# A change to a kernel

A Trainium2 kernel in raw Bass. Each change is traced through the code before it is run; then its result is given, and at the end why.

## The inputs

From the reference program:

~~~python
kernel_name = 'mk_lm_tower_d1_tok_ids512_r4_daef56'
~~~

The reference program's inputs, by name, type and shape:

~~~text
x: int32 [16, 256]
fside_BS_position: float32 [16, 256]
L0_tok_embeddings: float32 [3072, 128]
L0_tok_centers: float32 [3072]
L0_tok_log_variances: float32 [3072]
L0_attn_W_DQ: float32 [128, 64]
L0_attn_W_UQ: float32 [64, 256]
L0_attn_W_QR: float32 [64, 256]
L0_attn_W_DKV: float32 [128, 128]
L0_attn_W_UK: float32 [128, 64]
L0_attn_W_UV: float32 [128, 128]
L0_attn_W_KR: float32 [128, 64]
L0_attn_W_VR: float32 [128, 512]
L0_attn_W_O: float32 [512, 128]
L0_attn_q_ln_w: float32 [64]
L0_attn_kv_ln_w: float32 [128]
L0_attn_q_head_norm_w: float32 [64]
L0_attn_k_head_norm_w: float32 [64]
L0_ffn_w1: float32 [64, 128, 256]
L0_ffn_b1: float32 [64, 256]
L0_ffn_w2: float32 [64, 256, 128]
L0_ffn_b2: float32 [64, 128]
L0_ffn_router_w: float32 [128, 64]
L0_ffn_router_b: float32 [64]
~~~

## The kernel

This version passes the check below. Parts that the changes do not touch are left out, as marked.

~~~python
from contextlib import ExitStack
import numpy as np
import concourse.bass as bass
from concourse import mybir
F32 = mybir.dt.float32
F32R = mybir.dt.float32r
I32 = mybir.dt.int32
ACT = mybir.ActivationFunctionType
ALU = mybir.AluOpType
AX = mybir.AxisListType
P = 128
BATCH, SEQ, DIM = 16, 256, 128
TOKENS = BATCH * SEQ
TILES = TOKENS // P
# ... lines 15 to 18 left out
HEADS, KV, HD, DN, DR = 8, 2, 64, 32, 32
GROUP = HEADS // KV
LQ, LKV = 64, 128
EXPERTS, HIDDEN, ACTIVE = 64, 256, 42
# ... lines 23 to 27 left out
GT = 512
GROUPS = 4
SWEEP_TOKENS = GROUPS * GT
SWEEPS = TOKENS // SWEEP_TOKENS
WRING = 4
# ... lines 33 to 37 left out
SPILL = BLOCKS * SLOTS
ROWS = SPILL + TOKENS
QUAD = 4
# ... lines 41 to 45 left out
NH = HEADS + KV
def after(eng, sem, value):
    if not isinstance(value, int) or value > 0:
        eng.wait_ge(sem, value)
# ... lines 50 to 60 left out
    def link(instruction):
        mark(instruction)
        settle()
# ... lines 64 to 72 left out
def in_range(t, n):
    return not isinstance(t, int) or 0 <= t < n
def lm_tower(nc, tok, pos, emb, centers, logvar, w_dq, w_uq, w_qr, w_dkv, w_uk, w_uv, w_kr, w_vr, w_o,
# ... lines 76 to 78 left out
    mixed_rows = nc.dram_tensor("mixed_rows", [SPILL, DIM], F32, kind="Internal").ap()
    with ExitStack() as whole:
        scattered = whole.enter_context(nc.semaphore("scattered"))
        rows_back = [whole.enter_context(nc.semaphore(f"rows_back{q}")) for q in range(TILES // QUAD)]
        def keep(name, shape, dt=F32):
            return whole.enter_context(nc.sbuf_tensor(name, shape, dt))
        h = keep("h", [P, TILES, DIM])
        ident = keep("ident", [P, P])
        ones_row = keep("ones_row", [1, P])
        mv = keep("mv", [P, TILES, 2])
        rstd = keep("rstd", [P, TILES])
        ones = keep("ones", [P, P])
        with ExitStack() as attention:
# ... lines 92 to 108 left out
            causal = part("causal", [P, P])
            wsum = part("wsum", [P, TILES])
            rsum = part("rsum", [P, TILES])
            source = part("source", [P, TILES], I32)
            mixed = part("mixed", [P, HRING, QUAD, DIM])
            stored = [attention.enter_context(nc.semaphore(f"mixed_stored{k}")) for k in range(HRING)]
            w_loaded = attention.enter_context(nc.semaphore("w_loaded"))
# ... lines 116 to 126 left out
            with ExitStack() as mid:
                qk = mid.enter_context(nc.sbuf_tensor("qk", [P, TILES, NH, HD], F32))
                v_all = mid.enter_context(nc.sbuf_tensor("v_all", [P, TILES, KV * HD], F32))
                rms = mid.enter_context(nc.sbuf_tensor("rms", [P, TILES, NH], F32))
                qkn = mid.enter_context(nc.sbuf_tensor("qkn", [P, 2, NH, HD], F32))
                v_s = mid.enter_context(nc.sbuf_tensor("v_s", [P, 2, 2, KV * HD], F32))
                q_t = mid.enter_context(nc.sbuf_tensor("q_t", [P, 2, GROUP, P], F32))
                k_t = mid.enter_context(nc.sbuf_tensor("k_t", [P, 2, SEQ], F32))
                neg_max = mid.enter_context(nc.sbuf_tensor("neg_max", [P, 4, HEADS], F32))
# ... lines 136 to 148 stand in the diff
            comb_t = last.enter_context(nc.sbuf_tensor("comb_t", [EXPERTS, TOKENS], F32))
            f = expert_buffers(nc, last)
            loader = ExpertLoads(f, comb_rows, w1, b1, w2, b2_rev)
            b1_t = last.enter_context(nc.sbuf_tensor("b1_t", [P, HIDDEN // P, EXPERTS], F32))
            act_out = last.enter_context(nc.sbuf_tensor("act_out", [P, 2, HIDDEN // P, GT], F32))
            scaled = last.enter_context(nc.sbuf_tensor("scaled", [P, WRING, HIDDEN // P, GT], F32))
            block = last.enter_context(nc.Block(name="route_experts"))
# ... lines 156 to 158 left out
def load_attention(sp, w, loaded, w_dq, w_uq, w_qr, w_dkv, w_uk, w_uv, w_kr, w_vr, w_o, q_ln, kv_ln, q_hn, k_hn,
                   rope_cos, rope_sin):
    def load(to, source):
        sp.dma_start(to, source).then_inc(loaded, 16)
        issued.append(to)
    issued = []
    half = DR // 2
# ... lines 166 to 185 left out
    for c in range(2):
        at = slice(c * half, (c + 1) * half)
# ... lines 188 to 190 left out
def embed_buffers(nc, ctx):
    def sb(name, shape):
        return ctx.enter_context(nc.sbuf_tensor(name, shape, F32))
# ... lines 194 to 198 left out
def embed_by_block(nc, tok, pos, centers, logvar, emb, e, ident, ones, ones_row, causal, npos, wsum, rsum, source, flag,
                   by_slot, mixed, mixed_rows, stored, scattered, load_weights):
    QUADS = TILES // QUAD
    LOADS = SLOT_TILES // QUAD
    table = e["table"]
    with ExitStack() as ctx:
        def sb(name, shape, dt=F32):
            return ctx.enter_context(nc.sbuf_tensor("b_" + name, shape, dt))
        def sem(name):
            handle = ctx.enter_context(nc.semaphore("b_" + name))
            numbers.append(handle.num)
            return handle
# ... lines 211 to 234 left out
        slot = sb("slot", [P, TILES])
        dest = sb("dest", [P, TILES], I32)
        square = sb("square", [P, 2, QUAD, P])
# ... lines 238 to 273 left out
        squared = sem("squared")
# ... lines 275 to 289 left out
        block = ctx.enter_context(nc.Block(name="by_block"))
# ... lines 291 to 294 left out
        def _(sp):
# ... lines 296 to 302 left out
            sp.dma_start(by_slot[0:SPILL, :].rearrange("(s p) d -> p s d", p=P),
                         zeros[:].unsqueeze(1).broadcast_to([P, SLOT_TILES, P])).then_inc(cleared, 16)
# ... lines 305 to 310 left out
            for i in range(LOADS):
                at = slice(i * QUAD * P, (i + 1) * QUAD * P)
                sp.dma_start(gauss_s[:, i * QUAD:(i + 1) * QUAD, :],
                             by_slot[at, :].rearrange("(s p) d -> p s d", p=P)).then_inc(slots_in[i], 16)
# ... lines 315 to 321 left out
        def _(pool):
            pool.memset(ident[:], 0.0).then_inc(consts, 1)
# ... lines 324 to 489 left out
        def _(pe):
# ... lines 491 to 493 left out
            pe.transpose(ps_a[:, TILES:2 * TILES], abs_rows[:], ident[0:TILES, 0:TILES]).then_inc(pos_turned, 1)
            def gather(q):
                pe.wait_ge(found_block, q + 1)
                if q >= 2:
                    pe.wait_ge(z_ready, q - 1)
                for k in range(QUAD):
                    t = q * QUAD + k
                    last = pe.matmul(of_tile(q, k), is_block[:, t * P:(t + 1) * P],
                                     blocks[:].rearrange("b a j -> b (a j)"), start=True, stop=True)
                last.then_inc(gathered, 1)
# ... lines 504 to 539 left out
def embed_general(nc, e, h, ident, npos, wsum_out, rsum_out, source, mixed_rows, stored, flag_of, spent):
    RING = 4
    PC = CHUNKS // PARTS
    cent, neg_prec, table = (e[k] for k in ("cent", "neg_prec", "table"))
    with ExitStack() as ctx:
        def sb(name, shape, dt=F32):
            return ctx.enter_context(nc.sbuf_tensor("g_" + name, shape, dt))
        def sem(name):
            return ctx.enter_context(nc.semaphore("g_" + name))
# ... lines 549 to 559 left out
        squared = sem("squared")
# ... lines 561 to 570 left out
        block = ctx.enter_context(nc.Block(name="g_embed"))
# ... lines 572 to 577 left out
        def _(act):
            def square(t, r):
                if in_range(t, TILES):
                    after(act, chosen, t - (RING - 1))
                    act.activation(z[:, r, :], cent[:], ACT.Square, bias=npos[:, bass.ds(t, 1)]).then_inc(squared, 1)
# ... lines 583 to 596 left out
            def body(act):
# ... lines 598 to 602 left out
                act.dma_start(mixed_rows[0:TOKENS, :].rearrange("(t p) d -> p t d", p=P), h[:]).then_inc(rows_out, 16)
# ... lines 604 to 606 left out
        def _(pool):
            def step(t, r):
                pool.wait_ge(squared, t + 1)
# ... lines 610 to 652 left out
        def _(pe):
            def turn(t, r, k):
                if in_range(t, TILES):
                    pe.wait_ge(chosen, t + 1)
                    after(pe, copied, (t - 1) * PARTS + (k + 1))
                    for c in range(PC):
                        at = (k * PC + c) * P
# ... lines 660 to 672 left out
                    turn(t, r, k)
                    multiply(t - 1, (r - 1) % 2, k)
            def body(pe):
                repeat(pe, step, TILES, RING)
# ... lines 677 to 683 stand in the diff
    half = DR // 2
    K_NOPE, V_AT = slice(0, KV * DN), slice(KV * DN, KV * (DN + HD))
    W_RES = slice(C_KR, C_COLS)
    RES_COLS = C_COLS - C_KR
    KR_AT, RES_AT = slice(0, KV * DR), slice(KV * DR, RES_COLS)
    KV_COLS = KV * (DN + HD)
    SS_KV, SS_Q = 2 * P, 2 * P + QUAD
    with ExitStack() as ctx:
        def sb(name, shape, dt=F32):
            return ctx.enter_context(nc.sbuf_tensor("p_" + name, shape, dt))
        def sem(name):
            return signals.enter_context(nc.semaphore("p_" + name))
# ... lines 696 to 715 left out
        turned_cos = sb("turned_cos", [P, 2, NH, DR])
        turned_sin = sb("turned_sin", [P, 2, NH, DR])
        sq = sb("sq", [P, 4, NH, HD])
        hs = sb("hs", [P, 2, QUAD, NH])
# ... lines 720 to 743 left out
        roped = sem("roped")
        squared = sem("squared")
        head_sums = sem("head_sums")
        hs_ready = sem("hs_ready")
# ... lines 748 to 762 stand in the diff
                dve.wait_ge(head_sums, (q + 1) * QUAD)
                dve.scalar_tensor_tensor(out=hs[:, b, :, 0:HEADS], in0=hs[:, b, :, 0:HEADS], scalar=1.0 / HD,
                                         in1=eps_q[:, b].unsqueeze(2).broadcast_to([P, QUAD, HEADS]),
                                         op0=ALU.mult, op1=ALU.add)
                dve.tensor_scalar(hs[:, b, :, HEADS:NH], hs[:, b, :, HEADS:NH], 1.0 / HD, RMS_EPS, ALU.mult,
                                  ALU.add).then_inc(hs_ready, 1)
        def head_rms(dve, q):
            if in_range(q, QUADS):
                dve.wait_ge(h_rooted, q + 1)
                dve.reciprocal(rms[:, q * QUAD:(q + 1) * QUAD, :], h_root[:]).then_inc(rms_ready, 1)
        @block.gpsimd
# ... lines 774 to 800 stand in the diff
                if in_range(q, QUADS):
                    act.wait_ge(var_ready, q + 1)
                    act.activation(x_root[:, q % 2], var_eps[:, q % 2], ACT.Sqrt).then_inc(x_rooted, 1)
            def norm_x(q):
                if in_range(q, QUADS):
                    act.wait_ge(ln_ready, q + 1)
                    after(act, x_turned, q)
                    for k in range(QUAD):
                        last = act.activation(xn[:, k, :], h[:, q * QUAD + k, :], ACT.Identity,
                                              scale=rstd[:, q % 2, k:k + 1], bias=shift[:, q % 2, k:k + 1])
                    last.then_inc(x_normed, 1)
            def copy_x(q):
                if in_range(q, QUADS):
                    act.wait_ge(x_turned, q + 1)
                    act.activation(x_t[:, q % 2], ps_xkv[:], ACT.Copy).then_inc(x_copied, 1)
# ... lines 816 to 823 left out
            def root_kv(q):
                if in_range(q, QUADS):
                    act.wait_ge(kv_mean_ready, q + 1)
                    act.activation(kv_root[:], kv_mean[:], ACT.Sqrt).then_inc(kv_rooted, 1)
            def copy_tile(n):
                if in_range(n, TILES):
# ... lines 830 to 837 left out
                    act.activation(qk[:, t, HEADS:NH, DN:HD], k_rope, ACT.Copy)
                    act.activation(v_all[:, t, :], ps_rkv[:, b, RES_COLS:RES_COLS + KV_COLS][:, V_AT], ACT.Copy,
                                   scale=rms_of).then_inc(tile_copied, 1)
            act.activation(warm[:], wsum[:, 0:1], ACT.Sqrt)
            root_x(0)
# ... lines 843 to 860 stand in the diff
            def statistics(q):
                if in_range(q, QUADS):
                    b, at = q % 2, slice(q * QUAD, (q + 1) * QUAD)
                    dve.wait_ge(rows_back[q], 16 * QUAD)
                    for k in range(QUAD):
                        last = dve.bn_stats(stats[:, k, :], h[:, q * QUAD + k, :])
                    link(last)
                    for k in range(QUAD):
                        last = dve.bn_aggr(mean_var[:, b, k, :], stats[:, k, :])
                    link(last)
                    dve.tensor_tensor(var_eps[:, b], mean_var[:, b, :, 1], eps_w[:, at], ALU.add
                                      ).then_inc(var_ready, 1)
            def deviations(q):
                if in_range(q, QUADS):
                    b = q % 2
                    dve.wait_ge(x_rooted, q + 1)
                    link(dve.reciprocal(rstd[:, b], x_root[:, b]))
                    dve.scalar_tensor_tensor(out=shift[:, b], in0=mean_var[:, b, :, 0], scalar=-1.0, in1=rstd[:, b],
                                             op0=ALU.mult, op1=ALU.mult).then_inc(ln_ready, 1)
            def latent_means(q):
                if in_range(q, QUADS):
                    after(dve, hs_ready, q - 1)
                    dve.wait_ge(ss_ready, q + 1)
                    dve.tensor_scalar(eps_q[:, q % 2], ps_cqs[:, SS_Q:SS_Q + QUAD], RMS_EPS / LQ, RMS_EPS * RMS_EPS,
                                      ALU.mult, ALU.add)
                    dve.tensor_scalar(kv_mean[:], ps_cqs[:, SS_KV:SS_KV + QUAD], 1.0 / LKV, RMS_EPS, ALU.mult, ALU.add
                                      ).then_inc(kv_mean_ready, 1)
            def latent_rms(q):
# ... lines 889 to 910 stand in the diff
                for g in range(2):
                    mark(dve.memset(halves[g * LQ:(g + 1) * LQ, k:k + 1], float(g == k)))
            dve.wait_ge(w_loaded, 16 * LOADS_OF_ATTENTION)
            dve.tensor_scalar(w["q"][:], w["q_in"][:], w["qln"][:, 0:1], None, ALU.mult)
            dve.tensor_scalar(w["kv"][:], w["kv_in"][:], w["kvln"][:, 0:1], None, ALU.mult)
            dve.scalar_tensor_tensor(out=w["k_scale"][:], in0=w["hn"][:, 0:1], scalar=float(HD) ** -0.5,
                                     in1=w["hn"][:, 1:2], op0=ALU.mult, op1=ALU.mult)
            dve.wait_ge(vr_turned, 1)
            dve.tensor_copy(vr_t[:].rearrange("p j d -> p (j d)"), ps_q[:, 0, :]).then_inc(vr_copied, 1)
            dve.wait_ge(m_ready, 1)
            dve.tensor_copy(w["latent"][:, C_RES:C_COLS], ps_rkv[:, 0, 0:DIM]).then_inc(w_ready, 1)
            statistics(0)
# ... lines 923 to 944 stand in the diff
            pe.wait_ge(w_loaded, 16 * LOADS_OF_ATTENTION)
            for j in range(GROUP):
                last = pe.transpose(ps_q[:, 0, j * P:(j + 1) * P], w["vr_in"][:, j].rearrange("k g d -> k (g d)"),
                                    ident[:])
# ... lines 949 to 979 left out
            def pair(n):
                if in_range(n, TILES):
# ... lines 982 to 991 left out
                    for m in range(2):
                        k, slot = ORDER[(n + m) % QUAD], (n + m) % SLOTS_OF
                        at = slice(k * P, (k + 1) * P)
# ... lines 995 to 999 left out
            for s in range(QUADS + 1):
                first = (s - 1) * QUAD
                pair(first)
                latents(s)
                pair(first + 2)
                sums(s)
# ... lines 1006 to 1020 stand in the diff
        def sb(name, shape, dt=F32):
            return ctx.enter_context(nc.sbuf_tensor(name, shape, dt))
        def sem(name):
            return signals.enter_context(nc.semaphore(name))
# ... lines 1025 to 1027 left out
        stats = sb("a_stats", [P, 6])
        mv_ring = sb("a_mv_ring", [P, 4, 2])
        warm = sb("a_warm", [P, 1])
        ps_qy = ctx.enter_context(nc.psum_tensor("ps_qy", [P, GROUP, P], F32))
# ... lines 1032 to 1037 stand in the diff
        k_copied = sem("k_copied")
        scored = sem("scored")
        masked = sem("masked")
        max_ready = sem("max_ready")
# ... lines 1042 to 1050 left out
        y_added = sem("y_added")
# ... lines 1052 to 1066 left out
        def _(act):
# ... lines 1068 to 1087 left out
            def copy_mv(u):
                if in_range(u, UNITS):
                    act.wait_ge(mv_ready, u + 4)
                    act.activation(mv[:, bass.ds(u, 4), :], mv_ring[:], ACT.Copy).then_inc(mv_copied, 1)
# ... lines 1092 to 1107 left out
        def _(pool):
            def norm_qk(u, r):
                if in_range(u, UNITS):
                    after(pool, q_turned, u - 1)
                    pool.tensor_tensor(qkn[:, r % 2], qk[:, u], rms[:, bass.ds(u, 1), :]
                                       .rearrange("p a n -> p (a n)").unsqueeze(2).broadcast_to([P, NH, HD]),
                                       ALU.mult).then_inc(qk_normed, 1)
            def copy_v(u, r):
                if in_range(u, UNITS):
                    q, s = r % 2, r // 2 % 2
                    after(pool, mixed, u - 2 - q)
                    pool.tensor_copy(v_s[:, s, q, :], v_all[:, u, :]).then_inc(v_ready, 1)
            def norm_p(u, r):
                if in_range(u, UNITS):
                    keys = (r % 2 + 1) * P
                    pool.wait_ge(rinv_ready, u + 1)
                    pool.tensor_tensor(sm[:, r, :, 0:keys], sm[:, r, :, 0:keys],
                                       rinv[:, r, :].unsqueeze(2).broadcast_to([P, HEADS, keys]), ALU.mult
                                       ).then_inc(p_normed, 1)
            def step(u, r):
# ... lines 1128 to 1133 stand in the diff
            def copy_q(u, r):
                if in_range(u, UNITS):
                    dve.wait_ge(q_turned, u + 1)
                    dve.tensor_copy(q_t[:, r % 2], ps_qy[:]).then_inc(q_copied, 1)
# ... lines 1138 to 1141 left out
            def add_y(u):
                if in_range(u, UNITS):
                    dve.wait_ge(y_ready, u + 1)
                    dve.tensor_tensor(h[:, u, :], h[:, u, :], ps_qy[:, 0, :], ALU.add).then_inc(y_added, 1)
# ... lines 1146 to 1163 left out
            def invert(u, r):
                if in_range(u, UNITS):
                    dve.wait_ge(exp_done, u + 1)
                    dve.reciprocal(rinv[:, r, :], rowsum[:, r, :]).then_inc(rinv_ready, 1)
            def statistics(u, slot):
                if in_range(u, UNITS):
                    hold(dve, y_added, u + 1)
                    if not isinstance(u, int) or u > 0:
                        hold(dve, mv_ready, u)
                    dve.bn_stats(stats[:], h[:, u, :]).then_inc(stats_ready, 1)
                    if slot == 0:
                        after(dve, mv_copied, u // 4)
                    hold(dve, stats_ready, u + 1)
                    dve.bn_aggr(mv_ring[:, slot, :], stats[:]).then_inc(mv_ready, 1)
# ... lines 1178 to 1192 left out
        def _(pe):
# ... lines 1194 to 1216 left out
            def turn_k(u, r):
                if in_range(u, UNITS):
                    pe.wait_ge(qk_normed, u + 1)
# ... lines 1220 to 1223 left out
            def mix(u, r):
                if in_range(u, UNITS):
# ... lines 1226 to 1232 left out
                    for k in range(q + 1):
                        for g in range(KV):
                            at = slice(g * HD, (g + 1) * HD)
# ... lines 1236 to 1239 left out
            def score(u, r):
                if in_range(u, UNITS):
# ... lines 1242 to 1245 left out
                    for n in (n for pair in range(GROUP) for n in (pair, pair + GROUP)):
                        at = slice(n // GROUP * HD, (n // GROUP + 1) * HD)
# ... lines 1248 to 1262 left out
            pe.wait_ge(res_added, TILES)
            all_steps(pe, step)
def route(nc, block, signals, h, ident, ones_row, router_rev, router_b_rev, mv, rstd, x_hi, x_lo, comb_t, comb_rows, f,
          b1_t, loader):
    QT = GT // P
    QUADS = TILES // QT
    HC = HIDDEN // P
    with ExitStack() as ctx:
        def sb(name, shape, dt=F32):
            return ctx.enter_context(nc.sbuf_tensor(name, shape, dt))
        def sem(name):
            return signals.enter_context(nc.semaphore(name))
        rw = sb("rw", [P, EXPERTS])
        rb = sb("rb", [1, EXPERTS])
        shifted = sb("r_shifted", [P, TILES])
        root = sb("r_root", [P, TILES])
        shift = sb("r_shift", [P, TILES])
        warm = sb("r_warm", [P, 1])
        xn = sb("r_xn", [P, 2, QT, DIM])
        x_s = sb("x_s", [P, 2, GT])
        comb = sb("comb", [P, 2, QT, EXPERTS])
        neg_max = sb("r_neg_max", [P, 2, QT])
        e1 = sb("e1", [P, 2, QT, EXPERTS])
        s1 = sb("s1", [P, 2, QT])
        neg_s1 = sb("neg_s1", [P, QT])
        neg_r1 = sb("neg_r1", [P, 2, QT])
        neg_p = sb("neg_p", [P, 2, QT, EXPERTS])
        e2 = sb("e2", [P, 2, QT, EXPERTS])
        left = sb("left", [P, QT, EXPERTS])
        low = sb("low", [P, QT, 8])
        top = sb("top", [P, 2, QT, EXPERTS])
        s2 = sb("s2", [P, QT])
# ... lines 1295 to 1300 stand in the diff
        rooted = sem("r_rooted")
        ln_step = sem("r_ln_step")
        ln_ready = sem("r_ln_ready")
# ... lines 1304 to 1317 left out
        comb_turned = sem("comb_turned")
        comb_copied = sem("comb_copied")
# ... lines 1320 to 1333 left out
        def copy_comb(act, q):
            if in_range(q, QUADS):
                act.wait_ge(comb_turned, q + 1)
                act.activation(comb_t[:, cols(q)], ps_c[0:EXPERTS, q % 2], ACT.Copy).then_inc(comb_copied, 1)
# ... lines 1338 to 1345 left out
        def _(sp):
            sp.dma_start(rw[:], router_rev).then_inc(loads, 16)
            sp.dma_start(rb[:], router_b_rev.rearrange("(a n) -> a n", a=1)).then_inc(loads, 16)
            def write_rows(q):
                sp.wait_ge(comb_copied, q + 1)
                sp.dma_start(comb_rows[:, cols(q)], comb_t[:, cols(q)]).then_inc(f["rows_out"], 16)
# ... lines 1352 to 1356 left out
            sp.wait_ge(f["rows_out"], 16 * GROUPS)
# ... lines 1358 to 1362 left out
        def _(act):
# ... lines 1364 to 1374 left out
            def copy_x(q):
                if in_range(q, QUADS):
                    b = q % 2
                    act.wait_ge(turned, q + 1)
                    after(act, x_used, q - 1)
                    act.activation(x_s[:, b], ps_x[:, b], ACT.Copy).then_inc(x_copied, 1)
                    act.activation(x_hi[:, cols(q)], ps_x[:, b], ACT.Copy).then_inc(hi_ready, 1)
# ... lines 1382 to 1422 left out
        def _(dve):
            dve.tensor_scalar(shifted[:], mv[:, :, 1], LN_EPS, None, ALU.add).then_inc(var_eps, 1)
# ... lines 1425 to 1429 left out
            def maximum(q):
                if in_range(q, QUADS):
                    b = q % 2
                    dve.wait_ge(logits, q + 1)
                    dve.tensor_reduce(neg_max[:, b], ps_l[:, b, 0:QT * EXPERTS].rearrange("p (k e) -> p k e", k=QT),
                                      AX.X, ALU.max, negate=True).then_inc(max_ready, 1)
# ... lines 1436 to 1445 left out
            def choose(q):
# ... lines 1447 to 1452 left out
                for n, (taken, op) in enumerate(rounds):
                    source = left if taken else neg_p[:, b]
                    for half, tiles in enumerate(halves):
                        if n:
                            dve.wait_ge(top_step, before + 2 * (n - 1) + half + 1)
# ... lines 1458 to 1517 left out
        def last_weights(act):
            weigh(act, QUADS - 1)
        def last_comb(act):
            copy_comb(act, QUADS - 1)
        def last_turn(pe):
            turn_comb(pe, QUADS - 1)
        return last_weights, last_comb, last_turn, b1_copied, hi_ready, x_used, exp_one, comb_copied
def expert_buffers(nc, ctx):
    def sb(name, shape, dt=F32):
        return ctx.enter_context(nc.sbuf_tensor(name, shape, dt))
    def sem(name):
        return ctx.enter_context(nc.semaphore(name))
    return {
        "w_raw": sb("w_raw", [P, WRING, 2, HIDDEN]),
        "w_hi": sb("w_hi", [P, WRING, 2, HIDDEN], F32R),
# ... lines 1533 to 1535 left out
        "b2_rows": sb("b2_rows", [EXPERTS, DIM]),
        "b1_in": sem("b1_in"),
        "b2_in": sem("b2_in"),
# ... lines 1539 to 1544 left out
class ExpertLoads:
    def __init__(self, f, comb_rows, w1, b1, w2, b2_rev):
        self.f, self.comb_rows, self.w1, self.b1, self.w2, self.b2_rev = f, comb_rows, w1, b1, w2, b2_rev
    def biases(self, sp):
        sp.dma_start(self.f["b1_rows"][:], self.b1).then_inc(self.f["b1_in"], 16)
        sp.dma_start(self.f["b2_rows"][:], self.b2_rev).then_inc(self.f["b2_in"], 16)
# ... lines 1551 to 1555 left out
    def row(self, sp, w, e, r):
        row = self.comb_rows[bass.ds(EXPERTS - 1 - e, 1), bass.ds(w * SWEEP_TOKENS, SWEEP_TOKENS)]
        sp.dma_start(self.f["c_row"][:, r, :], row.broadcast_to([P, SWEEP_TOKENS])).then_inc(self.f["row_in"][r], 16)
def split_weights(pool, f, e, r, loaded, free=None):
    w_raw, w_hi, w_lo = f["w_raw"], f["w_hi"], f["w_lo"]
# ... lines 1561 to 1563 left out
    pool.tensor_copy(w_hi[:, r], w_raw[:, r]).then_inc(f["hi_copied"], 1)
    pool.wait_ge(f["hi_copied"], e + 1)
    pool.tensor_tensor(w_lo[:, r], w_raw[:, r], w_hi[:, r].bitcast(F32), ALU.subtract).then_inc(f["w_split"], 1)
def experts(nc, block, signals, h, ident, x_hi, x_lo, comb_t, f, loader, b1_t, act_out, scaled, routed, out):
    LAG = 4
    RING = LAG
    STEPS = GROUPS * EXPERTS
    BODY = GROUPS * WRING
    ROUNDS = EXPERTS // WRING
    HC = HIDDEN // P
    GTILES = GT // P
    with ExitStack() as ctx:
        def sb(name, shape, dt=F32):
            return ctx.enter_context(nc.sbuf_tensor(name, shape, dt))
        def sem(name):
            return signals.enter_context(nc.semaphore(name))
        w_hi, w_lo, c_row, b2_rows, b2_in, row_in, w_split = (
            f[k] for k in ("w_hi", "w_lo", "c_row", "b2_rows", "b2_in", "row_in", "w_split"))
        s_hi = sb("s_hi", [P, RING, HC, GT], F32R)
        s_lo = sb("s_lo", [P, RING, HC, GT], F32R)
# ... lines 1584 to 1586 left out
        ps_y = ctx.enter_context(nc.psum_tensor("f_ps_y", [P, GROUPS, GT], F32))
# ... lines 1588 to 1590 left out
        hi_ready = sem("s_hi_ready")
        lo_ready = sem("s_lo_ready")
        summed = sem("summed")
        y_copied = sem("y_copied")
        y_turned = sem("y_turned")
        y_added = sem("f_y_added")
# ... lines 1597 to 1602 stand in the diff
            def load(w, e, r):
                hold(sp, w_split, w * EXPERTS + e - (WRING - 1))
                loader.weights(sp, e, r)
                hold(sp, scaled_ready, (w * EXPERTS + e) * GROUPS - (WRING - 1) * GROUPS)
                loader.row(sp, w, e, r)
            def store(w):
                for g in range(GROUPS):
                    sp.wait_ge(y_added, w * GROUPS + g + 1)
# ... lines 1611 to 1616 left out
            sp.wait_ge(f["rows_out"], 16 * (TOKENS // GT))
# ... lines 1618 to 1623 left out
            sp.wait_ge(stored, 16 * SWEEPS * GROUPS)
# ... lines 1625 to 1636 left out
        def _(act):
# ... lines 1638 to 1643 left out
            def high(S, r, reuse):
                act.wait_ge(scaled_ready, S + 1)
                if reuse:
                    act.wait_ge(summed, S - (LAG - 1))
                act.activation(s_hi[:, r % RING], scaled[:, r % RING], ACT.Copy).then_inc(hi_ready, 1)
            def copy_y(w, g):
                act.wait_ge(summed, w * STEPS + (STEPS - GROUPS + g + 1))
                act.activation(y_t[:, g, :], ps_y[:, g, :], ACT.Copy).then_inc(y_copied, 1)
            act.activation(warm[:], ident[:, 0:1], ACT.Gelu)
            act.wait_ge(b1_copied, 1)
# ... lines 1654 to 1668 stand in the diff
                        high(start + i * BODY + (r - 1), (r - 1) % BODY, True)
            high(SWEEPS * STEPS - 1, BODY - 1, True)
            for g in range(GROUPS):
                copy_y(SWEEPS - 1, g)
        @block.vector
        def _(dve):
            def scale(S, rows_loaded, r, reuse):
# ... lines 1676 to 1678 left out
                if reuse:
                    dve.wait_ge(lo_ready, S - (RING - 1))
                dve.wait_ge(gelu_done, S + 1)
# ... lines 1682 to 1684 left out
            def low(S, r):
                dve.wait_ge(hi_ready, S + 1)
                dve.tensor_tensor(s_lo[:, r % RING], scaled[:, r % RING], s_hi[:, r % RING].bitcast(F32), ALU.subtract
                                  ).then_inc(lo_ready, 1)
            def add_y(w, g):
                dve.wait_ge(y_turned, w * GROUPS + (g + 1))
                tiles = slice(w * (GROUPS * GTILES) + g * GTILES, w * (GROUPS * GTILES) + (g + 1) * GTILES)
                dve.tensor_tensor(h[:, tiles, :], h[:, tiles, :], ps_y[:, g, :].rearrange("p (t d) -> p t d", d=DIM),
                                  ALU.add).then_inc(y_added, 1)
            for w in range(SWEEPS):
# ... lines 1695 to 1705 stand in the diff
                        low(start + i * BODY + (r - 1), (r - 1) % BODY)
            low(SWEEPS * STEPS - 1, BODY - 1)
            for g in range(GROUPS):
                add_y(SWEEPS - 1, g)
        @block.tensor
        def _(pe):
            def tokens(w, g):
                return slice(w * SWEEP_TOKENS + g * GT, w * SWEEP_TOKENS + (g + 1) * GT)
            def first(S, e, w, r, reuse):
# ... lines 1715 to 1717 left out
                if reuse:
                    pe.wait_ge(gelu_done, S - 1)
                for c in range(HC):
                    at = slice(c * P, (c + 1) * P)
                    to = ps_h[:, r % 2, c, :]
                    pe.matmul(to, w_hi[:, k, 0, at], x_hi[:, tokens(w, g)], start=True, stop=False)
# ... lines 1724 to 1741 stand in the diff
                    last = pe.transpose(ps_y[:, g, t * P:(t + 1) * P], y_t[:, g, t * P:(t + 1) * P], ident[:])
                last.then_inc(y_turned, 1)
# ... lines 1744 to 1776 stand in the diff
def kernel(**inputs):
    import concourse.bacc as _bacc
    from concourse.bass_utils import run_bass_kernel_spmd as _run
    half = DR // 2
    inv_freq = 1.0 / 500000.0 ** (np.arange(0, DR, 2, dtype=np.float32) / DR)
    freqs = np.outer(np.arange(SEQ, dtype=np.float32), inv_freq)
    cos, sin = np.cos(freqs).astype(np.float32), np.sin(freqs).astype(np.float32)
# ... lines 1784 to 1811 left out
~~~

## The check

Each version is built for the chip and then run in the instruction-level simulator with its race detector on. The run must end, and the outputs must be finite and agree with the reference within bounds. A version can fail by a data race, a semaphore race, a deadlock, NaN or inf, wrong values, a read of memory that it has not written, or a refusal by the build. The simulator fills memory that was never written with NaN and refuses most reads of bytes that still belong to an earlier tile.

## Change 1, to the kernel above

~~~diff
--- before.py
+++ after.py
@@ -136,13 +136,12 @@
                 rowsum = mid.enter_context(nc.sbuf_tensor("rowsum", [P, 4, HEADS], F32))
                 rinv = mid.enter_context(nc.sbuf_tensor("rinv", [P, 4, HEADS], F32))
                 rms_ready = mid.enter_context(nc.semaphore("rms_ready"))
-                qk_normed = mid.enter_context(nc.semaphore("qk_normed"))
                 res_added = mid.enter_context(nc.semaphore("res_added"))
                 block = mid.enter_context(nc.Block(name="front_attend"))
                 last_heads = front(nc, block, mid, h, ident, ones, w, w_loaded, wsum, rsum, source, mixed_rows, stored, rows_back,
-                                   qk, v_all, rms, rms_ready, res_added, qkn, qk_normed)
-                attend(nc, block, mid, h, ident, causal, w["out"], w["k_scale"], qk, v_all, rms, res_added, qkn, v_s, q_t,
-                       k_t, neg_max, rowsum, rinv, qk_normed, mv, *last_heads)
+                                   qk, v_all, rms, rms_ready, res_added)
+                attend(nc, block, mid, h, ident, causal, w["out"], w["k_scale"], qk, v_all, rms, rms_ready, res_added,
+                       qkn, v_s, q_t, k_t, neg_max, rowsum, rinv, mv, *last_heads)
         with ExitStack() as last:
             x_hi = last.enter_context(nc.sbuf_tensor("x_hi", [P, TOKENS], F32R))
             x_lo = last.enter_context(nc.sbuf_tensor("x_lo", [P, TOKENS], F32R))
@@ -677,7 +676,7 @@
                 step(TILES, 0)
             engine_program(pe, "pe", body)
 def front(nc, block, signals, h, ident, ones, w, w_loaded, wsum, rsum, source, mixed_rows, stored, rows_back, qk, v_all,
-          rms, rms_ready, res_added, qkn, qk_normed):
+          rms, rms_ready, res_added):
     QUADS = TILES // QUAD
     ORDER = (0, 2, 1, 3)
     SLOTS_OF = 3
@@ -748,15 +747,25 @@
         h_rooted = sem("h_rooted")
         def tile_of(n):
             return n // QUAD * QUAD + ORDER[n % QUAD]
+        def both(n):
+            first = tile_of(n)
+            return slice(first, first + 3, 2)
+        def both_in_quad(n):
+            return slice(ORDER[n % QUAD], ORDER[n % QUAD] + 3, 2)
+        def square(act, n):
+            if in_range(n, TILES):
+                act.wait_ge(roped, n + 2)
+                after(act, head_sums, n - 2)
+                act.activation(sq[:, n % 4:n % 4 + 2], qk[:, both(n)], ACT.Square).then_inc(squared, 2)
         def root_heads(act, q):
             if in_range(q, QUADS):
                 act.wait_ge(hs_ready, q + 1)
                 act.activation(h_root[:], hs[:, q % 2], ACT.Sqrt).then_inc(h_rooted, 1)
         def sum_up(dve, n):
             if in_range(n, TILES):
-                dve.wait_ge(squared, n + 1)
-                dve.tensor_reduce(hs[:, n // QUAD % 2, ORDER[n % QUAD], :], sq[:, n % 4], AX.X, ALU.add
-                                  ).then_inc(head_sums, 1)
+                dve.wait_ge(squared, n + 2)
+                dve.tensor_reduce(hs[:, n // QUAD % 2, both_in_quad(n), :], sq[:, n % 4:n % 4 + 2], AX.X, ALU.add
+                                  ).then_inc(head_sums, 2)
         def head_means(dve, q):
             if in_range(q, QUADS):
                 b = q % 2
@@ -774,27 +783,10 @@
         def _(pool):
             for k in range(HRING):
                 pool.wait_ge(stored[k], 16 * STORES_OF)
-            def gather(q):
-                if in_range(q, QUADS):
-                    for t in range(q * QUAD, (q + 1) * QUAD):
-                        pool.indirect_dma_start(h[:, t, :], None, mixed_rows,
-                                                bass.IndirectOffsetOnAxis(ap=source[:, t:t + 1], axis=0)
-                                                ).then_inc(rows_back[q], 16)
-            def square(n):
-                pool.wait_ge(roped, n + 1)
-                after(pool, head_sums, n - 3)
-                pool.tensor_tensor(sq[:, n % 4], qk[:, tile_of(n)], qk[:, tile_of(n)], ALU.mult).then_inc(squared, 1)
-            for q in range(3):
-                gather(q)
-            for q in range(QUADS):
-                gather(q + 3)
-                if q == QUADS - 1:
-                    pool.wait_ge(rms_ready, 1)
-                    for u in range(2):
-                        pool.tensor_tensor(qkn[:, u], qk[:, u], rms[:, u, :].unsqueeze(2).broadcast_to([P, NH, HD]),
-                                           ALU.mult).then_inc(qk_normed, 1)
-                for n in range(q * QUAD, (q + 1) * QUAD):
-                    square(n)
+            for t in range(TILES):
+                pool.indirect_dma_start(h[:, t, :], None, mixed_rows,
+                                        bass.IndirectOffsetOnAxis(ap=source[:, t:t + 1], axis=0)
+                                        ).then_inc(rows_back[t // QUAD], 16)
         @block.scalar
         def _(act):
             def root_x(q):
@@ -843,18 +835,22 @@
             norm_x(0)
             copy_x(0)
             root_x(1)
+            norm_x(1)
             for s in range(QUADS + 1):
                 first = (s - 1) * QUAD
-                norm_x(s + 1)
+                square(act, first - 2)
                 copy_tile(first)
                 copy_tile(first + 1)
+                root_heads(act, s - 2)
                 copy_c(s)
                 copy_tile(first + 2)
                 copy_tile(first + 3)
+                square(act, first)
+                copy_x(s + 1)
+                root_kv(s)
                 root_x(s + 2)
-                root_kv(s)
-                copy_x(s + 1)
-                root_heads(act, s - 2)
+                norm_x(s + 2)
+            square(act, TILES - 2)
         @block.vector
         def _(dve):
             mark, settle, link = chain(dve, dve_step, 0)
@@ -889,22 +885,26 @@
                 if in_range(q, QUADS):
                     dve.wait_ge(kv_rooted, q + 1)
                     dve.reciprocal(kv_rms[:, q % 2], kv_root[:]).then_inc(kv_ready, 1)
-            def rotate(n):
+            def residual(n):
                 if in_range(n, TILES):
-                    t, b = tile_of(n), n % 2
-                    x = qk[:, t, :, DN:HD]
-                    cos = w["cos"][:, t % 2:t % 2 + 1, :].broadcast_to([P, NH, DR])
-                    sin = w["sin"][:, t % 2:t % 2 + 1, :].broadcast_to([P, NH, DR])
+                    t = tile_of(n)
                     dve.wait_ge(tile_copied, n + 1)
                     dve.scalar_tensor_tensor(out=h[:, t, :], in0=h[:, t, :], scalar=rsum[:, t:t + 1],
                                              in1=ps_rkv[:, n % SLOTS_OF, RES_AT], op0=ALU.mult, op1=ALU.add
                                              ).then_inc(res_added, 1)
-                    dve.tensor_tensor(turned_sin[:, b, :, 0:half], qk[:, t, :, DN + half:HD], sin[:, :, 0:half],
+            def rotate(n):
+                if in_range(n, TILES):
+                    parity = tile_of(n) % 2
+                    pair = qk[:, both(n)]
+                    cos = w["cos"][:, parity:parity + 1, :].unsqueeze(1).broadcast_to([P, 2, NH, DR])
+                    sin = w["sin"][:, parity:parity + 1, :].unsqueeze(1).broadcast_to([P, 2, NH, DR])
+                    after(dve, roped, n)
+                    dve.tensor_tensor(turned_sin[:, :, :, 0:half], pair[:, :, :, DN + half:HD], sin[:, :, :, 0:half],
                                       ALU.mult)
-                    dve.tensor_tensor(turned_sin[:, b, :, half:DR], qk[:, t, :, DN:DN + half], sin[:, :, half:DR],
+                    dve.tensor_tensor(turned_sin[:, :, :, half:DR], pair[:, :, :, DN:DN + half], sin[:, :, :, half:DR],
                                       ALU.mult)
-                    link(dve.tensor_tensor(turned_cos[:, b], x, cos, ALU.mult))
-                    dve.tensor_tensor(x, turned_cos[:, b], turned_sin[:, b], ALU.add).then_inc(roped, 1)
+                    link(dve.tensor_tensor(turned_cos[:], pair[:, :, :, DN:HD], cos, ALU.mult))
+                    dve.tensor_tensor(pair[:, :, :, DN:HD], turned_cos[:], turned_sin[:], ALU.add).then_inc(roped, 2)
             link(dve.scalar_tensor_tensor(out=eps_w[:], in0=wsum[:], scalar=LN_EPS, in1=wsum[:], op0=ALU.mult,
                                           op1=ALU.mult))
             for k in range(2):
@@ -923,22 +923,27 @@
             deviations(0)
             statistics(1)
             deviations(1)
-            for s in range(QUADS + 1):
+            latent_means(0)
+            latent_rms(0)
+            statistics(2)
+            deviations(2)
+            for s in range(1, QUADS + 1):
                 first = (s - 1) * QUAD
+                sum_up(dve, first - 4)
+                sum_up(dve, first - 2)
+                head_means(dve, s - 2)
+                residual(first)
+                residual(first + 1)
                 rotate(first)
-                rotate(first + 1)
                 statistics(s + 2)
-                sum_up(dve, first - 2)
+                head_rms(dve, s - 2)
+                residual(first + 2)
+                residual(first + 3)
+                latent_means(s)
                 rotate(first + 2)
-                rotate(first + 3)
+                latent_rms(s)
                 deviations(s + 2)
-                sum_up(dve, first - 1)
-                head_means(dve, s - 2)
-                sum_up(dve, first)
-                latent_means(s)
-                latent_rms(s)
-                sum_up(dve, first + 1)
-                head_rms(dve, s - 2)
+            sum_up(dve, TILES - 4)
             settle()
         @block.tensor
         def _(pe):
@@ -1006,15 +1011,14 @@
                 turn_x(s + 1)
         def last_head_sums(dve):
             sum_up(dve, TILES - 2)
-            sum_up(dve, TILES - 1)
             head_means(dve, QUADS - 1)
         def last_head_roots(act):
             root_heads(act, QUADS - 1)
         def last_head_rms(dve):
             head_rms(dve, QUADS - 1)
         return last_head_sums, last_head_roots, last_head_rms
-def attend(nc, block, signals, h, ident, causal, w_out, k_scale, qk, v_all, rms, res_added, qkn, v_s, q_t, k_t, neg_max,
-           rowsum, rinv, qk_normed, mv, last_head_sums, last_head_roots, last_head_rms):
+def attend(nc, block, signals, h, ident, causal, w_out, k_scale, qk, v_all, rms, rms_ready, res_added, qkn, v_s, q_t,
+           k_t, neg_max, rowsum, rinv, mv, last_head_sums, last_head_roots, last_head_rms):
     UNITS = 2 * BATCH
     FIRST_EXPS = 5
     with ExitStack() as ctx:
@@ -1032,6 +1036,7 @@
         ps_ko = ctx.enter_context(nc.psum_tensor("ps_ko", [P, GROUP, P], F32))
         ps_s = ctx.enter_context(nc.psum_tensor("ps_s", [P, HEADS, SEQ], F32))
         ps_p = ctx.enter_context(nc.psum_tensor("ps_p", [P, HEADS, P], F32))
+        qk_normed = sem("qk_normed")
         q_turned = sem("q_turned")
         k_turned = sem("k_turned")
         q_copied = sem("q_copied")
@@ -1128,6 +1133,9 @@
                 norm_qk(u + 2, (r + 2) % 4)
                 copy_v(u - 3, (r - 3) % 4)
                 norm_p(u - 3, (r - 3) % 4)
+            pool.wait_ge(rms_ready, 1)
+            norm_qk(0, 0)
+            norm_qk(1, 1)
             all_steps(pool, step)
         @block.vector
         def _(dve):
@@ -1295,6 +1303,7 @@
         r2 = sb("r2", [P, 2, QT])
         ps_x = ctx.enter_context(nc.psum_tensor("r_ps_x", [P, 2, GT], F32))
         ps_l = ctx.enter_context(nc.psum_tensor("ps_l", [P, 2, 512], F32))
+        ctx.enter_context(nc.psum_tensor("r_unused", [P, 2, GT], F32))
         ps_c = ctx.enter_context(nc.psum_tensor("r_ps_c", [P, 2, GT], F32))
         loads = sem("r_loads")
         var_eps = sem("r_var_eps")
@@ -1597,6 +1606,7 @@
         stored = sem("stored")
         last_weights, last_comb, last_turn, b1_copied, hi_copied_x, x_used, exp_one, comb_copied = routed
         QUADS_OF_ROUTE = TOKENS // GT
+        FIRST_OF_COMB = 2
         y_tokens = out.rearrange("b s d -> (b s) d").rearrange("(w t p) d -> w p t d", w=SWEEPS, p=P)
         @block.sync
         def _(sp):
@@ -1654,15 +1664,15 @@
             for w in range(SWEEPS):
                 start = w * STEPS
                 for r in range(BODY):
+                    if w and 1 <= r <= GROUPS:
+                        copy_y(w - 1, r - 1)
                     gelu(start + r, r // GROUPS, r)
-                    if w == 0 and r == 1:
-                        last_weights(act)
                     if w or r:
                         high(start + (r - 1), (r - 1) % BODY, w > 0 or r - 1 >= LAG)
                     if w == 0 and r == 1:
+                        last_weights(act)
+                    if w == 0 and r == 4:
                         last_comb(act)
-                    if w and 1 <= r <= GROUPS:
-                        copy_y(w - 1, r - 1)
                 with act.Fori(1, STEPS // BODY) as i:
                     for r in range(BODY):
                         gelu(start + i * BODY + r, i * WRING + r // GROUPS, r)
@@ -1695,11 +1705,11 @@
                 start = w * STEPS
                 rows = w * (16 * ROUNDS)
                 for r in range(BODY):
+                    if w and 2 <= r < 2 + GROUPS:
+                        add_y(w - 1, r - 2)
                     scale(start + r, rows + 16, r, w > 0 or r >= RING)
                     if w or r:
                         low(start + (r - 1), (r - 1) % BODY)
-                    if w and 2 <= r < 2 + GROUPS:
-                        add_y(w - 1, r - 2)
                 with dve.Fori(1, STEPS // BODY) as i:
                     for r in range(BODY):
                         scale(start + i * BODY + r, rows + i * 16 + 16, r, True)
@@ -1724,18 +1734,19 @@
                     pe.matmul(to, w_hi[:, k, 0, at], x_lo[:, tokens(w, g)], start=False, stop=False)
                     last = pe.matmul(to, w_lo[:, k, 0, at], x_hi[:, tokens(w, g)], start=False, stop=True)
                 last.then_inc(hidden, 1)
-            def second(S, r, last_step):
+            def second(S, r, first_step, last_step):
                 g, k, slot = r % GROUPS, r // GROUPS, r % RING
                 pe.wait_ge(lo_ready, S + 1)
                 for c in range(HC):
                     at = slice(c * P, (c + 1) * P)
-                    pe.matmul(ps_y[:, g, :], w_hi[:, k, 1, at], s_hi[:, slot, c, :], start=False, stop=False)
+                    pe.matmul(ps_y[:, g, :], w_hi[:, k, 1, at], s_hi[:, slot, c, :], start=first_step and c == 0,
+                              stop=False)
                     pe.matmul(ps_y[:, g, :], w_hi[:, k, 1, at], s_lo[:, slot, c, :], start=False, stop=False)
                     last = pe.matmul(ps_y[:, g, :], w_lo[:, k, 1, at], s_hi[:, slot, c, :], start=False,
                                      stop=last_step and c == HC - 1)
                 last.then_inc(summed, 1)
             def bias_y(w, g):
-                pe.matmul(ps_y[:, g, :], b2_rows[:], comb_t[:, tokens(w, g)], start=True, stop=False)
+                pe.matmul(ps_y[:, g, :], b2_rows[:], comb_t[:, tokens(w, g)], start=False, stop=False)
             def turn_y(w, g):
                 pe.wait_ge(y_copied, w * GROUPS + (g + 1))
                 for t in range(GTILES):
@@ -1744,33 +1755,32 @@
             pe.wait_ge(hi_copied_x, QUADS_OF_ROUTE)
             pe.wait_ge(x_used, QUADS_OF_ROUTE)
             pe.wait_ge(exp_one, QUADS_OF_ROUTE)
+            pe.wait_ge(b2_in, 16)
             for w in range(SWEEPS):
                 start = w * STEPS
                 for r in range(BODY):
+                    if LAG <= r < LAG + GROUPS:
+                        after(pe, y_added, (w - 1) * GROUPS + (r - LAG + 1))
+                    if w == 0 and r == LAG + FIRST_OF_COMB:
+                        pe.wait_ge(comb_copied, QUADS_OF_ROUTE)
                     if r >= LAG:
-                        second(start + (r - LAG), r - LAG, False)
+                        second(start + (r - LAG), r - LAG, r - LAG < GROUPS, False)
                     elif w:
-                        second(start - LAG + r, BODY - LAG + r, True)
+                        second(start - LAG + r, BODY - LAG + r, False, True)
                     first(start + r, w * EXPERTS + r // GROUPS, w, r, w > 0 or r >= 2)
-                    if w == 0 and r == 1:
+                    if w == 0 and r == LAG - 1:
                         last_turn(pe)
-                    if w == 0 and r == LAG - 1:
-                        pe.wait_ge(b2_in, 16)
-                        pe.wait_ge(comb_copied, QUADS_OF_ROUTE)
-                        for g in range(GROUPS):
-                            bias_y(w, g)
                     if w and 1 <= r <= GROUPS:
                         turn_y(w - 1, r - 1)
-                    if w and 2 <= r < 2 + GROUPS:
-                        pe.wait_ge(y_added, (w - 1) * GROUPS + (r - 1))
-                        bias_y(w, r - 2)
+                    if r >= BODY - GROUPS:
+                        bias_y(w, r - (BODY - GROUPS))
                 with pe.Fori(1, STEPS // BODY) as i:
                     for r in range(BODY):
                         at = start + i * BODY
-                        second(at + (r - LAG), (r - LAG) % BODY, False)
+                        second(at + (r - LAG), (r - LAG) % BODY, False, False)
                         first(at + r, w * EXPERTS + i * WRING + r // GROUPS, w, r, True)
             for r in range(LAG):
-                second(SWEEPS * STEPS - LAG + r, BODY - LAG + r, True)
+                second(SWEEPS * STEPS - LAG + r, BODY - LAG + r, False, True)
             for g in range(GROUPS):
                 turn_y(SWEEPS - 1, g)
 _OUTS = [((BATCH, SEQ, DIM), "float32")]
~~~

### Trace

1. Hunks, in order.
   - Lifetimes: `qk_normed` moves into `attend`; `rms_ready` is passed there.
   - `front`: `square` moves from Pool to ACT, in pairs; `sum_up` is paired over `sq` and `hs`; increments are 2.
   - Pool of `front`: only the 32 gathers stay.
   - ACT and DVE loops of `front`: reordered; `rotate` is split into `residual` and a paired `rotate`.
   - `attend`: Pool waits `rms_ready` 1, then `norm_qk(0)` and `norm_qk(1)`.
   - `route`: `r_unused` takes 2 PSUM banks.
   - `experts` ACT: `last_weights` goes after `high(0)`, `last_comb` to r=4, `copy_y` earlier.
   - `experts` DVE: `add_y` earlier.
   - `experts` PE: `second` starts the group, `bias_y` goes to r=12..15, `last_turn` to r=3, and the comb wait to r=6.

2. Pair indices. `ORDER` is (0,2,1,3). `both(0)` is tiles 0,2; `both(2)` is 1,3; `both(30)` is `slice(29, 32, 2)`, inside 32. `both_in_quad` gives 0,2 or 1,3. ACT squares n=0 at s=1, 2 and 4 at s=2, 26 and 28 at s=8, then 30. DVE sums 0,2 at s=2, 24,26 at s=8, then 28 and finally 30. Every tile is covered once.

3. Are the `sq` slots reused too soon? `square(4)` overwrites slots 0,1 after `head_sums` 2, which `sum_up(0)` gives. `square(28)` needs 26, given by `sum_up(24)` at s=8. `hs[q%2]` is rewritten two trips later, after `head_rms(q)` waited `h_rooted`. These hold.

4. Operands: `pair[:, :, :, DN:HD]` is [128,2,10,32], partition plus three free dims; the broadcast cos has the same shape. `turned_*` now use both slots, guarded by `after(dve, roped, n)` with n = 0, 2, 4. All are SBUF operands on DVE or ACT. Increments of 2 match waits of `n + 2`; the Trainium skill lists compute semaphores as stepping by 1, but nothing printed shows the builder refusing 2.

5. Deadlock in `front`? At s=0, ACT runs `copy_c(0)`, `copy_x(1)`, `root_kv(0)`, `root_x(2)`, `norm_x(2)`; DVE runs `latent_means(0)`, `latent_rms(0)`, `statistics(2)`, `deviations(2)`. Each wait meets an earlier partner. At s=2, `sum_up(2)` waits `squared` 4, from the first ACT item. `root_heads(0)` waits `hs_ready` 1, posted before `residual(4)`. At s=8, `square(30)` waits `roped` 32 from `rotate(30)`. No cycle appears among the printed waits; the PE internals are left out.

6. Removed Pool work. `norm_qk(0)` and `(1)` follow `rms_ready` 1, after both rotations of quad 0. Later `norm_qk(3)` waits `q_turned` 2, so PE has passed `res_added` 32. `residual(31)` comes after `head_rms(6)`, so rms for quads 0 to 6 exists. This closes.

7. PSUM in `experts`. Route banks are x 0-1, l 2-3, unused 4-5, c 6-7. If `ps_h` (4 banks, its line left out) comes first, `ps_y` is 4-7. Groups 0,1 use 4,5; group 2 starts at r=6 behind `comb_copied` 8. `second` clears once, with `first_step and c == 0`, and the later `bias_y` adds. For w=1, r=4..7 wait `y_added` 1..4, and DVE adds at r=2..5 after `y_turned` 1..4. PE at r=1..4 turns after `y_copied`, from ACT at the head of the same trips. No stall, and each bank is waited for.

8. Which SBUF do the delayed route calls use? `route` allocates in its own `ctx`, closed at return; `experts` then opens its own and allocates `s_hi` first, `s_lo` next. Assuming the freed range is reused from the same base, route offsets per partition are: rw 0, rb 256, shifted 512, root 640, shift 768, warm 896, xn about 900-928 (4096 B), x_s about 5000 (4096 B), comb about 9100-11170. Its half b=1 is about 10120-11170. Then neg_max 32, e1 2048, s1/neg_s1/neg_r1 80, neg_p 2048 and e2 2048 give `e2[:, 1]` at about 16400-17420; left 1024 and low 128 put `top` at about 18570-20620.
   `s_hi` slots are 4096 B: slot 2 is 8192-12288. `s_lo` slot 0 is 16384-20480.

9. Old order. ACT r=1 was `gelu(1)`, `last_weights`, `high(0)`, `last_comb`. `low(0)` waits `hi_ready` 1, so it followed the weights. `last_comb` waits `comb_turned` 8, so `high(1)` and `high(2)` followed PE's read of `comb[:, 1]`. `high(0)` itself touches only 0-4096.

10. New order, `comb`. PE r=3 is `first(3)` then `last_turn`, reading `comb[:, 1]`, since QUADS-1=7 is odd. ACT r=3 is `gelu(3)`, which waits for the hidden result of `first(3)`, then `high(2)`: `act.wait_ge(scaled_ready, S + 1)` = 3 with `reuse` False. Does anything make it wait for the turn? `comb_turned` 8 is waited only in `last_comb` at r=4, after `high(3)`. `scaled_ready` 3 comes from DVE's `scale(2)`, behind `gelu_done` 3, and not from the turn. So `high(2)` writes `s_hi[:, 2]` over about 10120-11170 unordered with the PE reads. `turn_comb`'s body is left out, but its role and `comb`'s shape make `comb[:, 1]` its input.

11. New order, weights. ACT r=1 is `gelu(1)`, `high(0)`, `last_weights`. `high(0)` posts `hi_ready` 1, and DVE r=1 runs `low(0)` once `scale(1)` is through, writing 16384-20480. That covers `e2[:, 1]` and most of `top[:, 1]`, which `weigh(7)` is likely to read on ACT. The body of `weigh` is left out, so this second overlap is probable only. The engines are unsynchronised except through semaphores, and none lies between.

12. Could the late `last_comb` also deadlock SP? It now needs `gelu(4)`, hence expert 1's weights. If SP loaded those only after `write_rows(7)`, there would be a cycle; the SP lines are left out, so this stays open.

13. Weighing. `front`, `attend` and the PSUM plan hold on the printed lines. The firmest fault is the reuse of route's freed SBUF: `high(2)` against the reads of `comb[:, 1]`, with the `low(0)` overlap likely before it. It depends on the two contexts sharing a base, which their nesting suggests. The race detector is expected to report unordered accesses.

Verdict before the run: it fails with a data race (chance of passing: 27 in 100).

### Result

The version failed with a data race.

~~~text
RaceCondition: Single-core race (core 0)
WRITE(s_lo) without proper synchronization with prior op READ(top) which is Activation instruction #795, but this WRITE is only synchronized with Activation instructions through #794.
Prior Instruction I-6017 : ACT Activation wait:S[comb_turned]>=6 out=[dt.float32@comb_set+256:[[512, 128], [1, 64]]] in=[dt.float32@top_set+256:[[512, 128], [1, 64]], 0, dt.float32@r2_set+4:[[8, 128], [1, 1]], 0] func=ActivationFunctionType.Copy 
Current Instruction I-6647 : DVE TensorTensor wait:S[s_hi_ready]>=1 out=[dt.float32r@s_lo_set:[[4096, 128], [1, 1024]]] in=[dt.float32@scaled_set:[[4096, 128], [1, 1024]], dt.float32@s_hi_set:[[4096, 128], [1, 1024]]] op=AluOpType.subtract  update:S[s_lo_ready]++1
~~~

## Trying a fix

Step 11 found this: DVE I-6647 is `low(0)`, writing `s_lo` after `s_hi_ready` 1; ACT I-6017 (#795) reads `top` at element 256, `top[:, 1]`, likely in `last_weights`. Synchronization reaches only #794. Weights must precede `high(0)`; step 10's twin needs `last_comb` before `high(2)`.

~~~diff
--- before.py
+++ after.py
@@ -1668,10 +1668,10 @@
                         copy_y(w - 1, r - 1)
                     gelu(start + r, r // GROUPS, r)
+                    if w == 0 and r == 1:
+                        last_weights(act)
+                    if w == 0 and r == 3:
+                        last_comb(act)
                     if w or r:
                         high(start + (r - 1), (r - 1) % BODY, w > 0 or r - 1 >= LAG)
-                    if w == 0 and r == 1:
-                        last_weights(act)
-                    if w == 0 and r == 4:
-                        last_comb(act)
                 with act.Fori(1, STEPS // BODY) as i:
                     for r in range(BODY):
~~~

`hi_ready` 1 now follows the weights, so `low(0)` is ordered after them, and `high(2)` follows `comb_turned` 8. PE reaches `last_turn` after `first(3)`, which needs `gelu_done` 2 only, so ACT waiting at r=3 closes no cycle, and no weights of expert 1 are needed. `high(1)` still precedes the turn but ends at byte 8192, below `comb` by step 8. Left-out allocations or a later fault in the new `ps_y` order could still fail it; a pass is more likely. Chance of passing: 83 in 100.

The patched version passed the check.

The run confirms that the patched order passes; it was not run on a chip. The patch cures the reported fault and gives up `last_weights` behind `high(0)` and `last_comb` at r=4. The move of `last_comb` also orders step 10's pair, but no run tested it alone. "needs `gelu_done` 2 only" says too much: the lines before that wait in `first` are left out, so the absence of a cycle was partly a guess.

## Why change 1 failed

The deciding rule: a wait on a semaphore orders only what came before the increment that it waits for. It comes from the code and the message, and the Trainium skill agrees that engines run independently and that unsynchronised access to one memory is a real hazard. Before the change, `last_weights` stood ahead of `high(0)` in ACT's queue, so the increment that releases `low(0)` came after the weights. In the change `high(0)` posts it first, so `low(0)` may write `s_lo` over the bytes of `top[:, 1]` that `last_weights` has still to read.

A chip could be harmed too, since overwritten `top` values would give wrong expert weights.

The trace in hindsight. The forecast was right. Step 11 named the reported fault but held it as probable, because the body of `weigh` is left out; the message supplies that read. Step 13 put the `comb` overlap of step 10 as firmest; that is a separate race, which no message named, though the printed order supports it. Its reader, `turn_comb`, is left out. Step 8's shared base was an assumption, and the message bears out an overlap. Step 12's doubt about a cycle does not arise in the patched version, which runs `last_comb` at r=3, before `gelu(4)`. Step 5 places `square(30)` at s=8; ACT runs it after the loop, and its wait is still met by `rotate(30)`.

To carry over. When calls left over from an earlier phase are moved among instructions of the next phase that reuse its freed SBUF, lay out the byte ranges of both. Then check that each overlapping write is ordered after the last old read or write of its bytes, by its own engine's program order and a completed access, or by a semaphore wait whose increment comes after that access.
